# A change to a kernel

A Trainium2 kernel in raw Bass. Each change is traced through the code before it is run; then its result is given, and at the end why.

## The inputs

From the reference program:

~~~python
kernel_name = 'mk_decoder_postln_d4_seqx_r8_d1dc69'
~~~

The reference program's inputs, by name, type and shape:

~~~text
x: float32 [8, 128, 128]
ctx_1024: float32 [8, 128, 128]
mask_Bx1xSxS2_bk1: bool [8, 1, 128, 128]
L0_attn_Wk: float32 [128, 128]
L0_attn_Wv: float32 [128, 128]
L0_attn_Wr: float32 [128, 128]
L0_attn_time_decay: float32 [128]
L0_attn_time_first: float32 [128]
L0_xattn_gamma_media: float32 [128]
L0_xattn_beta_media: float32 [128]
L0_xattn_gamma_lat: float32 [128]
L0_xattn_beta_lat: float32 [128]
L0_xattn_Wq: float32 [128, 1024]
L0_xattn_bq: float32 [1024]
L0_xattn_Wkv: float32 [128, 2048]
L0_xattn_bkv: float32 [2048]
L0_xattn_Wo: float32 [1024, 128]
L0_xattn_bo: float32 [128]
L0_ffn_router_w: float32 [8, 128]
L0_ffn_w13: float32 [8, 128, 512]
L0_ffn_w2: float32 [8, 256, 128]
L1_attn_rot_w: float32 [3, 128]
L1_attn_scale: float32 [1]
L1_attn_bias: float32 []
L1_xattn_Wq: float32 [128, 128]
L1_xattn_bq: float32 [128]
L1_xattn_Wk: float32 [128, 128]
L1_xattn_bk: float32 [128]
L1_xattn_Wv: float32 [128, 128]
L1_xattn_bv: float32 [128]
L1_xattn_Wo: float32 [128, 128]
L1_xattn_bo: float32 [128]
L1_ffn_w_gate: float32 [384, 128]
L1_ffn_w_up: float32 [384, 128]
L1_ffn_w_down: float32 [128, 384]
L2_attn_mix_k: float32 [1, 1, 128]
L2_attn_mix_v: float32 [1, 1, 128]
L2_attn_mix_r: float32 [1, 1, 128]
L2_attn_W_key: float32 [128, 128]
L2_attn_W_value: float32 [128, 128]
L2_attn_W_receptance: float32 [128, 128]
L2_attn_W_output: float32 [128, 128]
L2_attn_time_decay: float32 [16]
L2_attn_time_first: float32 [16]
L2_xattn_wq: float32 [128, 128]
L2_xattn_bq: float32 [128]
L2_xattn_wk: float32 [128, 128]
L2_xattn_bk: float32 [128]
L2_xattn_wv: float32 [128, 128]
L2_xattn_bv: float32 [128]
L2_xattn_wo: float32 [128, 128]
L2_xattn_bo: float32 [128]
L2_ffn_ln1_w: float32 [128]
L2_ffn_ln2_w: float32 [128]
L2_ffn_wq: float32 [128, 128]
L2_ffn_wk: float32 [128, 64]
L2_ffn_wv: float32 [128, 64]
L2_ffn_wo: float32 [128, 128]
L2_ffn_router_w: float32 [128, 8]
L2_ffn_w_gate: float32 [8, 128, 448]
L2_ffn_w_up: float32 [8, 128, 448]
L2_ffn_w_down: float32 [8, 448, 128]
L3_attn_A_log: float32 [64]
L3_attn_WB: float32 [64, 128]
L3_attn_WC: float32 [128, 64]
L3_attn_D: float32 [128]
L3_attn_Wg: float32 [64, 128]
L3_attn_bg: float32 [64]
L3_attn_Wout: float32 [128, 128]
L3_attn_bout: float32 [128]
L3_attn_gamma: float32 [128]
L3_attn_beta: float32 [128]
L3_ffn_router_w: float32 [160, 128]
L3_ffn_expert_bias: float32 [160]
L3_ffn_w_gate: float32 [160, 64, 128]
L3_ffn_w_down: float32 [160, 128, 64]
L3_ffn_w_gate_shared: float32 [64, 128]
L3_ffn_w_down_shared: float32 [128, 64]
~~~

## The kernel

This version passes the check below. Parts that the changes do not touch are left out, as marked.

~~~python
from contextlib import ExitStack
import concourse.bass as bass
from concourse import mybir
F32 = mybir.dt.float32
F32R = mybir.dt.float32r
BF16 = mybir.dt.bfloat16
U8 = mybir.dt.uint8
ALU = mybir.AluOpType
ACT = mybir.ActivationFunctionType
AX = mybir.AxisListType
P = 128
B = 8
T = B * P
HALF = T // 2
HB = B // 2
NH, HD = 16, 8
ROWG = 4
GH = NH // ROWG
XH = 8
E = 8
NE, TOPK = 160, 8
# ... lines 22 to 27 stand in the diff
QMAX = 32767.0
NEG = -1e15
PACK = [
    ("center", P), ("mean", P), ("ident", P),
    ("l0_wk", P), ("l0_wr", P), ("l0_wv", P), ("l0_td", 1),
    ("x0_wq", XH * P), ("x0_wk", XH * P), ("x0_wv", XH * P), ("x0_wo", XH * P),
    ("x0_bq", XH), ("x0_bv", XH), ("x0_bo", 1), ("x0_gm", 1), ("x0_bm", 1), ("x0_gl", 1), ("x0_bl", 1),
    ("m0_router", E),
# ... lines 36 to 44 left out
    ("f2_wv", P), ("f2_wo", P), ("m2_router", E), ("cos", P), ("sin", P),
# ... lines 46 to 57 left out
M2_CH, M2_ROWS = 4, 112
LAYERS = 12
FOLDED = (0, 1, 4, 5, 6, 7, 9, 10)
SUMMED = (2, 3, 8, 11)
RING = 1408
# ... lines 63 to 71 stand in the diff
        sems = {}
        def S(name):
            if name not in sems:
                sems[name] = ctx.enter_context(nc.semaphore(name))
            return sems[name]
        ps = ctx.enter_context(nc.psum_tensor("ps", [P, 8, 512], F32))
        pack = sb("pack", [P, PACK_COLS])
# ... lines 79 to 81 left out
        xT = sb("xT", [P, T])
        ctxT = sb("ctxT", [P, T])
        ctx_tm = sb("ctx_tm", [P, T])
        mask8 = sb("mask8", [P, T], U8)
        maskb = sb("maskb", [P, T], BF16)
        caus = sb("caus", [P, P], BF16)
# ... lines 88 to 93 stand in the diff
        small = sb("small", [P, 64])
        eps5 = small[:, 0:1]
        eps6 = small[:, 1:2]
        eps_down = small[:, 54:55]
        round_up, round_down = small[:, 2:3], small[:, 3:4]
        raw_bo, bo = small[:, 56:60], small[:, 60:64]
        wsum = sb("wsum", [P, B])
        l3_in = sb("l3_in", [P, P])
        ring = sb("ring", [P, 2, RING])
# ... lines 103 to 105 left out
        arena = sb("arena", [P, ARENA])
        def A(lo, *shape):
            n = 1
            for s in shape:
                n *= s
            v = arena[:, lo:lo + n]
            if len(shape) == 2:
                v = v.rearrange("p (a b) -> p a b", a=shape[0])
            elif len(shape) == 3:
                v = v.rearrange("p (a b c) -> p a b c", a=shape[0], b=shape[1])
            elif len(shape) == 4:
                v = v.rearrange("p (a b c d) -> p a b c d", a=shape[0], b=shape[1], c=shape[2])
            return v
        def half(buf, p):
            return buf[:, p * HALF:(p + 1) * HALF]
        def bank(n):
            return ps[:, n, :]
        ident = W("ident")
        def linked(eng, name):
            count = [0]
            def link(ins):
                count[0] += 1
                ins.then_inc(S(name), 1)
                eng.wait_ge(S(name), count[0])
# ... lines 130 to 155 left out
        def norm_scalar(act, tag, eps=None, src=None, down=False, d_bank=2, var_bank=4, ready=None, bias=0.0, rstd=rstd):
            for p in range(2):
                if ready is not None:
                    ready(p)
                elif src is None:
# ... lines 161 to 178 left out
        def fill(n, spare):
            for _ in range(n):
                nc.tensor.matmul(bank(spare), zeros[:, 0:P], zeros[:, :], start=True, stop=True, skip_group_check=True)
# ... lines 182 to 230 left out
        m_lg = A(0, B, E)
        m_e = A(64, B, E)
        m_mx = A(128, B)
        m_ahead = A(192, B * E * E)
        m_rank = A(1216, B, E)
        m_w = A(1280, B, E)
# ... lines 237 to 242 left out
        zeros = sb("zeros", [P, HALF], BF16)
# ... lines 244 to 282 left out
        ones1 = sb("ones1", [1, P])
        ones8 = sb("ones8", [P, GH, 4 * HD])
        q_top = sb("q_top", [1, 8])
# ... lines 286 to 312 left out
        t_top = A(2560, B, TOPK)
        t_s = A(2624, B)
        t_w = A(2688, B, NE)
        t_scaled = A(3968, B, NE)
        t_parts = A(5248, B * SETS * P // 2).bitcast(BF16).rearrange("p (b s c) -> p b s c", b=B, s=SETS)
# ... lines 318 to 323 stand in the diff
        def credited(eng, *names):
            for name in names:
                eng.sem_inc(S(name), CREDIT.get(name, 1))
        WAVES, UNITS = 2 * B, (E * 2 * M0_CH, E * 2 * M2_CH)
        LEFT = {"a_kproj": 2, "a_qproj": 2, "a_q_ready": 2, "a_k_ready": 2, "a_kb0": GH, "a_kb1": GH, "a_vproj": 1, "a_v_ready": 1,
                "a_scores": WAVES, "a_mx": WAVES, "a_z": WAVES, "a_p": WAVES, "a_turned": WAVES,
                "a_pt": WAVES, "a_weighed": B, "a_rec": B, "a_oT": B, "a_rope_k": 0, "a_rope_q": 0,
                "m_logits": 1, "m_lg": 1, "m_e": 1, "m_pad": 1, "m_parts": 3, "m_wturned": 1, "m_wT": 1, "m_spread": 2 * E, "m_xw": 2 * E,
# ... lines 332 to 338 stand in the diff
        def waits(eng, t):
            kind, run = RUN[t]
            def before(name):
                left = LEFT[kind + name]
                return sum(left[0:run]) if isinstance(left, tuple) else run * left
            return lambda name, v: eng.wait_ge(S(kind + name), v + before(name) + CREDIT.get(kind + name, 0))
# ... lines 345 to 352 left out
        def narrow_values_tensor(pe, t, src, first):
            for b in range(B):
                ins = nc.tensor.matmul(ps[:, first + b // HB, (b % HB) * P:(b % HB + 1) * P], src[:, b * P:(b + 1) * P], W(t + "_wv"),
                                       start=True, stop=True, skip_group_check=True)
            ins.then_inc(R(t, "_vproj"), 1)
        def narrow_tensor(pe, t, qsrc, rope, mask, wo, done="y_ready"):
            wait = waits(pe, t)
            mm = nc.tensor.matmul
            if rope:
                for p in range(2):
                    pe.wait_ge(S("f2_h"), p + 1)
                    for first, names, signal in ((4, ("_wk", "_wkr"), "_kproj"), (0, ("_wq", "_wqr"), "_qproj")):
                        for k, name in enumerate(names):
                            ins = mm(bank(first + 2 * k + p), W(t + name), half(qsrc, p), start=True, stop=True)
# ... lines 367 to 372 left out
            def scores(b, v):
                for r in range(2 * v, 2 * v + 2):
                    if mask is not None:
                        rows = mask[:, :] if mask is caus else mask[:, b * P:(b + 1) * P]
                        mm(bank(r), identb[:, :], rows.unsqueeze(1).to_broadcast([P, GH, P]), start=True, stop=False, skip_group_check=True)
# ... lines 378 to 435 left out
        def narrow_spread_scalar(act, t, p):
            waits(act, t)("_k_ready", p + 1)
            for n in range(GH):
                nc.scalar.activation(half(a_kb[:, n, :], p), half(a_k, p), ACT.Copy,
# ... lines 440 to 444 left out
        def narrow_values_scalar(act, t, first):
            waits(act, t)("_vproj", 1)
            act.wait_ge(S("a_zeros"), 1)
            for p in range(2):
                ins = nc.scalar.activation(a_v[:, HB * p:HB * (p + 1), :, 0:HD].rearrange("p b h d -> p (b h) d"),
                                           bank(first + p).rearrange("p (n d) -> p n d", d=HD), ACT.Copy)
            ins.then_inc(R(t, "_v_ready"), 1)
        def narrow_scalar(act, t, rope, scale, bq=None):
# ... lines 453 to 461 left out
            def copies(b, v, w):
                wait("_turned", w + 1)
                nc.scalar.activation(a_pt[:, b % 2, NH // 2 * v:NH // 2 * (v + 1), :],
                                     ps[:, 4:6, :].rearrange("p a (n q) -> p (a n) q", n=4), ACT.Copy).then_inc(R(t, "_pt"), 1)
# ... lines 466 to 472 left out
        def narrow_rope_vector(dve, t):
            wait = waits(dve, t)
            for p in range(2):
                for k, (first, proj, part) in enumerate(((4, "_kproj", "_rope_k"), (0, "_qproj", "_rope_q"))):
                    wait(proj, p + 1)
                    for m, tab in enumerate(("cos", "sin")):
                        nc.vector.tensor_tensor(a_rope[:, k, m, p].rearrange("p (b t) -> p b t", b=HB),
                                                bank(first + 2 * m + p).rearrange("p (b t) -> p b t", b=HB),
                                                W(tab).unsqueeze(1).to_broadcast([P, HB, P]), ALU.mult).then_inc(R(t, part), 1)
# ... lines 482 to 486 left out
        def narrow_vector(dve, t, meanwhile=None):
            wait = waits(dve, t)
            def maxima(v, w):
# ... lines 490 to 495 left out
                nc.vector.tensor_tensor(a_p[:, v], sc, a_mx[:, v].unsqueeze(2).to_broadcast([P, NH // 2, P]),
# ... lines 497 to 517 left out
        def input_high(act, t, src, ready):
            for p in range(2):
                ready(p)
                nc.scalar.activation(half(m_xh, p), half(src, p), ACT.Copy).then_inc(R(t, "_xh"), 1)
# ... lines 522 to 525 left out
        def split_weights(pool, t, slot, areas, count):
            for rows, cols in areas:
                ins = nc.gpsimd.tensor_tensor(m_wh[0:rows, slot, cols], ring[0:rows, slot, cols],
                                              zeros[0:rows, 0:1].to_broadcast([rows, cols.stop - cols.start]), ALU.add)
                ins.then_inc(R(t, "_wh"), 1)
            waits(pool, t)("_wh", count + len(areas))
            for rows, cols in areas:
                ins = nc.gpsimd.tensor_tensor(m_wl[0:rows, slot, cols], ring[0:rows, slot, cols], m_wh[0:rows, slot, cols], ALU.subtract)
            ins.then_inc(R(t, "_split"), 1)
        def hidden_high(act, t, n, p, rows, src):
            waits(act, t)("_hid", n + 1)
            nc.scalar.activation(m_hh[0:rows, p], ps[0:rows, src, :], ACT.Copy).then_inc(R(t, "_hh"), 1)
        def hidden_low(dve, t, n, p, rows, src):
            waits(dve, t)("_hh", n + 1)
            nc.vector.tensor_tensor(m_hl[0:rows, p], ps[0:rows, src, :], m_hh[0:rows, p], ALU.subtract).then_inc(R(t, "_hl"), 1)
        def route_tensor(pe, t, src, spare):
            for b in range(B):
                ins = nc.tensor.matmul(ps[:, 2, b * E:(b + 1) * E], src[:, b * P:(b + 1) * P], W(t + "_router"),
# ... lines 544 to 554 left out
        def route_vector(dve, t, zterm, link):
            V = nc.vector
            waits(dve, t)("_logits", 1)
            lg = ps[:, 2, 0:B * E].rearrange("p (b e) -> p b e", b=B)
            link(V.tensor_reduce(m_mx, lg, AX.X, ALU.max))
            V.tensor_tensor(m_lg, lg, m_mx.unsqueeze(2).to_broadcast([P, B, E]), ALU.subtract).then_inc(R(t, "_lg"), 1)
            waits(dve, t)("_e", 1)
            flat = m_e.rearrange("p b e -> p (b e)")
            for size, col in ((4, 0), (2, 4), (1, 6)):
                two = flat.rearrange("p (g h i) -> p g h i", h=2, i=size)
                rows = m_ahead.rearrange("p (g h i c) -> p g h i c", h=2, i=size, c=E)
                n = B * E // (2 * size)
                for mine, others, ahead in ((0, 1, ALU.is_gt), (1, 0, ALU.is_ge)):
                    ins = V.tensor_tensor(rows[:, :, mine, :, col:col + size],
                                          two[:, :, others, :].unsqueeze(2).to_broadcast([P, n, size, size]),
                                          two[:, :, mine, :].unsqueeze(3).to_broadcast([P, n, size, size]), ahead)
            link(ins)
            link(V.tensor_reduce(m_rank, m_ahead.rearrange("p (b e c) -> p b e c", b=B, c=E)[:, :, :, 0:E - 1], AX.X, ALU.add))
# ... lines 573 to 579 left out
            link(V.tensor_tensor(m_w, m_w, m_d.unsqueeze(2).to_broadcast([P, B, E]), ALU.mult))
            waits(dve, t)("_pad", 1)
            for k in range(3):
                part = m_parts[:, :, k:3 * E:3]
# ... lines 584 to 592 left out
        def mix_tensor(pe, t, CH, ROWS):
# ... lines 594 to 597 left out
            for p in range(2):
                mm(bank(p), zeros[:, 0:P], zeros[:, :], start=True, stop=False, skip_group_check=True)
            def spread(e, p):
                if not isinstance(e, int) or e > 0:
                    wait("_xwl", 2 * e + p)
                mm(bank(spread_bank(e, p)), sel8[:, bass.ds(e * P, P)], half(m_wT, p), start=True, stop=True).then_inc(R(t, "_spread"), 1)
            def weights(slot, at, n, rows=P):
                return m_wh[0:rows, slot, at:at + n], m_wl[0:rows, slot, at:at + n]
            def gate(e, slot, u, n):
                c, p = u // 2, u % 2
                if u == 0:
                    wait("_split", e + 1)
                if not isinstance(n, int) or n >= 1:
                    wait("_silu", n)
# ... lines 612 to 621 left out
            def down(slot, c, p, n, final):
                wait("_hl", n + 1)
                mm3(bank(p), *weights(slot, 2 * CH * ROWS + c * P, P, ROWS), m_hh[0:ROWS, p], m_hl[0:ROWS, p],
                    False, final).then_inc(S("y_ready") if final else R(t, "_down"), 1)
            def body(i, last_pair):
                for slot in range(2):
                    e = 2 * i + slot
                    last_expert = last_pair and slot == 1
                    for u in range(UPE):
                        n = UPE * e + u
                        if u == 0 and not last_expert:
                            spread(e + 1, 0)
                        if u < UPE - 2:
                            gate_up(e, slot, u + 2, n + 2)
                        elif not last_expert:
                            gate_up(e + 1, 1 - slot, u + 2 - UPE, n + 2)
                        down(slot, u // 2, u % 2, n, last_expert and u >= UPE - 2)
                        if u == 1 and not last_expert:
                            spread(e + 1, 1)
# ... lines 641 to 643 left out
            for p in range(2):
                spread(0, p)
            up(0, 0, 0, 0)
            gate_up(0, 0, 1, 1)
            with pe.Fori(0, E // 2 - 1) as i:
                body(i, False)
            body(E // 2 - 1, True)
        def mix_scalar(act, t, CH, ROWS):
            wait = waits(act, t)
            UPE = 2 * CH
            def silu(n, p):
                wait("_gate", n + 1)
                nc.scalar.activation(m_sg[0:ROWS, p], ps[0:ROWS, 2, :], ACT.Silu).then_inc(R(t, "_silu"), 1)
            def weighted_high(e, slot, p):
                wait("_xw", 2 * e + p + 1)
                nc.scalar.activation(half(m_xwh[:, slot], p), bank(spread_bank(e, p)), ACT.Copy).then_inc(R(t, "_xwh"), 1)
            def body(i, last_pair):
                for slot in range(2):
                    e = 2 * i + slot
                    last_expert = last_pair and slot == 1
                    for u in range(UPE):
                        n = UPE * e + u
                        if not (last_expert and u == UPE - 1):
                            wait("_down", n)
                            hidden_high(act, t, n + 1, (u + 1) % 2, ROWS, 3 + (u + 1) % 4)
                        if not (last_expert and u >= UPE - 2):
                            silu(n + 2, u % 2)
                        if u in (0, 2) and not last_expert:
                            weighted_high(e + 1, 1 - slot, u // 2)
            nc.scalar.preload_act_table(ACT.Silu)
# ... lines 674 to 679 left out
            with act.Fori(0, E // 2 - 1) as i:
                body(i, False)
            body(E // 2 - 1, True)
            log_tables()
        def mix_vector(dve, t, src, CH, ROWS):
            wait = waits(dve, t)
            UPE = 2 * CH
            def weighted(e, p):
                wait("_spread", 2 * e + p + 1)
# ... lines 689 to 693 left out
            def hidden(n, u):
                wait("_silu", n + 1)
                wait("_up", n + 1)
                nc.vector.tensor_tensor(ps[0:ROWS, 3 + u % 4, :], m_sg[0:ROWS, u % 2], ps[0:ROWS, 3 + u % 4, :], ALU.mult).then_inc(R(t, "_hid"), 1)
            def body(i, last_pair):
                for slot in range(2):
                    e = 2 * i + slot
                    last_expert = last_pair and slot == 1
                    for u in range(UPE):
                        n = UPE * e + u
                        if not (last_expert and u == UPE - 1):
                            hidden(n + 1, u + 1)
                        if u in (0, 2) and not last_expert:
                            weighted(e + 1, u // 2)
                        hidden_low(dve, t, n, u % 2, ROWS, 3 + u % 4)
                        if u in (1, 3) and not last_expert:
                            weighted_low(e + 1, 1 - slot, u // 2)
# ... lines 711 to 715 left out
            with dve.Fori(0, E // 2 - 1) as i:
                body(i, False)
            body(E // 2 - 1, True)
        def mix_gpsimd(pool, t, src, CH, ROWS):
# ... lines 720 to 727 left out
            with pool.Fori(1, E // 2) as i:
# ... lines 729 to 731 left out
        def mix_load(sp, t, up_in, down_in, CH, ROWS):
            def load(e, slot):
                sp.dma_start(ring[:, slot, 0:2 * CH * ROWS], up_in[bass.ds(e, 1), :, :].rearrange("e p n -> p (e n)")).then_inc(R(t, f"_load{slot}"), 16)
                sp.dma_start(ring[0:ROWS, slot, 2 * CH * ROWS:2 * CH * ROWS + CH * P],
                             down_in[bass.ds(e, 1), :, :].rearrange("e p n -> p (e n)")).then_inc(R(t, f"_load{slot}"), 16)
            load(0, 0)
            load(1, 1)
            with sp.Fori(1, E // 2) as i:
                for slot in range(2):
                    waits(sp, t)("_split", 2 * i + slot - 1)
                    load(2 * i + slot, slot)
        SCALE8 = HD ** -0.5
        @block.sync
        def _(sp):
            def load_piece(n):
                lo = PIECE_ENDS[n - 1] if n else 0
                sp.dma_start(pack[:, lo:PIECE_ENDS[n]], pack_in[:, lo:PIECE_ENDS[n]]).then_inc(S(f"pack_{n}"), 16)
            sp.dma_start(xT[:, :], xT_in).then_inc(S("x_loaded"), 16)
            load_piece(0)
            sp.dma_start(ctxT[:, :], ctxT_in).then_inc(S("ctx_loaded"), 16)
            load_piece(1)
            sp.dma_start(identb[:, :], identb_in).then_inc(S("consts"), 16)
# ... lines 754 to 759 stand in the diff
                load_piece(n)
            sp.dma_start(ctx_tm[:, :], ctx_in).then_inc(S("ctxtm_loaded"), 16)
            mix_load(sp, "m0", m0_up_in, m0_down_in, M0_CH, M0_ROWS)
            waits(sp, "m0")("_split", E)
            mix_load(sp, "m2", m2_up_in, m2_down_in, M2_CH, M2_ROWS)
# ... lines 765 to 776 stand in the diff
            sp.wait_ge(S("stored"), 32)
        @block.tensor
        def _(pe):
            mm = nc.tensor.matmul
            pe.wait_ge(S("filled"), 6)
# ... lines 782 to 834 left out
            def x_scores(b, v, slot):
                if v == 0:
                    pe.wait_ge(S("x0_qs"), b + 1)
                for i in range(4):
                    ins = mm(ps[:, 2 * v + i // 2, (i % 2) * 256:(i % 2 + 1) * 256], x_qs[:, slot, 4 * v + i, :],
                             x_kv[:, bass.ds(b, 1), :, :].rearrange("p o s k -> p (o s k)"), start=True, stop=True, skip_group_check=True)
# ... lines 841 to 858 left out
            def x_body(i, final):
                for k in range(4):
                    w = 4 * i + k
                    x_turn(k % 2, w)
                    if not (final and k >= 2):
# ... lines 864 to 867 left out
            with pe.Fori(0, B // 2 - 1) as i:
# ... lines 869 to 873 left out
            for p in range(2):
                for h in range(XH):
                    ins = mm(bank(p), x_u[:, h, :], half(x_q[:, h, :], p), start=False, stop=(h == XH - 1), skip_group_check=True)
                ins.then_inc(S("y_ready"), 1)
# ... lines 878 to 884 stand in the diff
            residual_norm_tensor(pe, 2)
            narrow_keys_tensor(pe, "x1")
            pe.wait_ge(S("l1_rot"), 1)
            wait_x(pe, 3)
# ... lines 889 to 1043 left out
            ins.then_inc(R("m3", "_logits"), 1)
# ... lines 1045 to 1050 left out
            wait = waits(pe, "m3")
            def weights(j, at):
                at += (j % 4) * 2 * P
                return m_wh[:, j // 4, at:at + P], m_wl[:, j // 4, at:at + P]
            def gate(i, j, p, n):
                if j % 4 == 0 and p == 0:
                    wait("_split", 2 * i + j // 4 + 1)
                if not isinstance(n, int) or n >= 2:
# ... lines 1059 to 1079 stand in the diff
            for p in range(2):
                gate(0, 0, p, p)
            fill(12, 7)
            for s in range(SETS):
                wait("_parts", 2 * SETS + s + 1)
                for b in range(B):
                    ins = nc.tensor.transpose(bankb(4 + s)[:, b * P:(b + 1) * P], t_parts[:, b, s, :], identb[:, :])
                ins.then_inc(R("m3", "_wturned"), 1)
            for p in range(2):
# ... lines 1089 to 1099 stand in the diff
            A_ = nc.scalar.activation
            act.wait_ge(S("filled"), 4)
            piece(act, "l0_td")
            A_(d_e, W("l0_td"), ACT.Exp).then_inc(S("l0_e"), 1)
            for p in range(2):
                act.wait_ge(S("l0_mm"), 2 * p + 2)
                A_(bank(4 + p), bank(4 + p), ACT.Sigmoid).then_inc(S("l0_sig"), 1)
# ... lines 1107 to 1111 left out
            A_(x_m.rearrange("p h d -> p (h d)"), ps[:, 6:8, :].rearrange("p a c -> p (a c)"), ACT.Copy,
# ... lines 1113 to 1115 left out
            A_(x_c, ps[:, 6, 0:XH], ACT.Copy, scale=P ** -0.5).then_inc(S("x0_m"), 1)
            act.wait_ge(S("x0_m"), 2)
            for n in range(0, 2 * XH, 2):
                h, p = n % XH, n // XH
                act.wait_ge(S("x0_qmm"), n + 1)
                A_(half(x_q[:, h, :], p), bank(4 + n % 4), ACT.Identity, bias=x_c[:, h:h + 1]).then_inc(S("x0_q0"), 1)
            def x_exps(v, w, first=False):
                act.wait_ge(S("x0_nm"), w + 1)
                if not first:
                    act.wait_ge(S("x0_turned"), w - 1)
                for i in range(4):
                    A_(x_p[:, v, i, :], ps[:, 2 * v + i // 2, (i % 2) * 256:(i % 2 + 1) * 256], ACT.Exp,
                       bias=x_nm[:, v, i:i + 1], accum_out=x_sum[:, v, i:i + 1]).then_inc(S("x0_p"), 1)
            def x_outputs(b, v, w):
                act.wait_ge(S("x0_weighed"), w + 1)
                A_(x_q[:, 4 * v:4 * v + 4, bass.ds(b * P, P)], bank(6 + v).rearrange("p (h t) -> p h t", h=4),
                   ACT.Copy).then_inc(S("x0_o"), 1)
            def x_body(i, final):
                for k in range(4):
                    w = 4 * i + k
                    act.wait_ge(S("x0_turned"), w + 1)
                    A_(x_pt[:, k % 2, 0, :], bank(4), ACT.Copy).then_inc(S("x0_ptA"), 1)
                    if k > 0:
                        x_outputs(2 * i + (k - 1) // 2, (k - 1) % 2, w - 1)
                    if not (final and k >= 2):
# ... lines 1141 to 1146 left out
            with act.Fori(0, B // 2 - 1) as i:
# ... lines 1148 to 1155 left out
            A_(g_n2, g_n, ACT.Ln).then_inc(S("l1_log"), 1)
            act.wait_ge(S("l1_log"), 1)
            A_(g_n, g_n2, ACT.Exp, scale=-0.5).then_inc(S("l1_root"), 1)
# ... lines 1159 to 1161 left out
            for p in range(2):
                act.wait_ge(S("l1_mm"), 3 * p + 1)
                A_(half(g_q, p), bank(p), ACT.Copy).then_inc(S("l1_qv"), 1)
                act.wait_ge(S("l1_mm"), 3 * p + 3)
                A_(g_v[:, HB * p:HB * (p + 1), :], bank(4 + p).rearrange("p (b d) -> p b d", b=HB), ACT.Copy).then_inc(S("l1_qv"), 1)
            for p in range(2):
                act.wait_ge(S("l1_z"), p + 1)
                A_(g_z[:, HB * p:HB * (p + 1), :], g_z[:, HB * p:HB * (p + 1), :], ACT.Exp).then_inc(S("l1_e"), 1)
            for p in range(2):
                act.wait_ge(S("l1_turned"), p + 1)
                A_(g_pt[:, HB * p:HB * (p + 1), :], bank(p).rearrange("p (b d) -> p b d", b=HB), ACT.Copy).then_inc(S("l1_pt"), 1)
            narrow_values_scalar(act, "x1", 4)
            narrow_spread_scalar(act, "x1", 0)
            for p in range(2):
                act.wait_ge(S("l1_in"), p + 1)
                A_(g_in[:, HB * p:HB * (p + 1)], g_in[:, HB * p:HB * (p + 1)], ACT.Ln).then_inc(S("l1_log"), 1)
                act.wait_ge(S("l1_log"), p + 2)
                A_(g_in[:, HB * p:HB * (p + 1)], g_in[:, HB * p:HB * (p + 1)], ACT.Exp, scale=-0.5).then_inc(S("l1_root"), 1)
# ... lines 1180 to 1185 left out
            A_(q_wT[:, 0:8, :].rearrange("p a k -> p (a k)"), ps[:, 6:8, :].rearrange("p a c -> p (a c)"), ACT.Copy).then_inc(S("f1_wT"), 1)
            A_(q_wT[:, 8, :], ps[:, 2, 0:P], ACT.Copy).then_inc(S("f1_wT"), 1)
            for k, dst in enumerate((q_up, q_gate)):
                for n in range(6):
                    act.wait_ge(S("f1_mm"), 6 * k + n + 1)
                    A_(dst[:, n * HALF:(n + 1) * HALF], bank(2 + n), ACT.Copy).then_inc(S("f1_up_gate"), 1)
            for c in range(3):
                act.wait_ge(S("f1_gq"), c + 2)
                A_(q_sig[:, c * T:(c + 1) * T], q_gate[:, c * T:(c + 1) * T], ACT.Sigmoid).then_inc(S("f1_sig"), 1)
            for m, (scale, bias) in enumerate(((q_i[:, 2:3], round_up), (1.0, round_down))):
                for c in range(3):
                    act.wait_ge(S("f1_up_gate"), 12 + m * (c + 1))
                    A_(q_up[:, c * T:(c + 1) * T], q_up[:, c * T:(c + 1) * T], ACT.Identity, scale=scale, bias=bias).then_inc(S("f1_up_gate"), 1)
# ... lines 1199 to 1203 left out
            A_(r_e, W("l2_td"), ACT.Exp).then_inc(S("l2_decay"), 1)
            A_(r_u, W("l2_tf"), ACT.Exp).then_inc(S("l2_decay"), 1)
            act.wait_ge(S("l2_decay"), 2)
            A_(r_dec, r_e, ACT.Exp, scale=-1.0).then_inc(S("l2_decay"), 1)
            for p in range(2):
                act.wait_ge(S("l2_mm"), 3 * p + 1)
                A_(half(r_ek, p), bank(p), ACT.Exp).then_inc(S("l2_ek"), 1)
            for p in range(2):
                act.wait_ge(S("l2_mm"), 3 * p + 3)
                A_(half(r_sig, p), bank(4 + p), ACT.Sigmoid).then_inc(S("l2_sig"), 1)
# ... lines 1214 to 1233 left out
            A_(s_a, W("l3_alog"), ACT.Exp).then_inc(S("l3_a"), 1)
            for p in range(2):
                act.wait_ge(S("l3_mm"), 2 * p + 1)
                A_(half(s_sig, p)[0:64, :], ps[0:64, 2 + p, :], ACT.Sigmoid, bias=W("l3_bg")[0:64, :]).then_inc(S("l3_sig"), 1)
# ... lines 1238 to 1240 left out
            for p in range(2):
                act.wait_ge(S("e_up"), p + 1)
                A_(half(e_a, p), bank(6 + p), ACT.Gelu_apprx_tanh).then_inc(S("e_act"), 1)
            log_tables()
            folded_norm_scalar(act, 10)
            input_high(act, "m3", xT, lambda p: wait_x(act, 11, p))
            for k in range(3):
                act.wait_ge(S("m3_route"), k + 1)
                A_(t_p[:, 3 * k:min(3 * k + 3, B), :], t_p[:, 3 * k:min(3 * k + 3, B), :], ACT.Sigmoid).then_inc(S("m3_prob"), 1)
            for p in range(2):
                act.wait_ge(S("m3_shared"), p + 1)
                A_(half(t_sh, p)[0:64, :], ps[0:64, 6 + p, :], ACT.Silu).then_inc(S("m3_sact"), 1)
            act.wait_ge(S("m3_route"), 4)
            for b in range(HB):
                A_(t_scaled[:, b, :], t_p[:, b, :], ACT.Copy, scale=t_s[:, b:b + 1]).then_inc(S("m3_prob"), 1)
            waits(act, "m3")("_pad", 1)
            for k in range(3):
# ... lines 1258 to 1279 stand in the diff
            norm_scalar(act, "11")
        @block.vector
        def _(dve):
            V = nc.vector
            link = linked(dve, "dve_step")
# ... lines 1285 to 1291 left out
            def center_rows(w, dst):
                total = wsum[0:w.shape[0], 0:w.shape[1]]
                link(V.tensor_reduce(total, w, AX.X, ALU.add))
                return V.scalar_tensor_tensor(out=dst, in0=total.unsqueeze(2).to_broadcast(list(w.shape)), scalar=-1.0 / P, in1=w,
# ... lines 1296 to 1304 left out
            for p in range(2):
                dve.wait_ge(S("l0_mm"), 2 * p + 1)
                for b in range(HB * p, HB * (p + 1)):
                    ins = V.tensor_tensor_scan(d_s[:, b * P:(b + 1) * P], d_w.to_broadcast([P, P]),
# ... lines 1309 to 1342 left out
            def x_body(i, final):
                for k in range(4):
# ... lines 1345 to 1347 left out
                    if not (final and k == 3):
                        x_normalise((k + 1) % 2, w + 1)
                    if not (final and k >= 2):
# ... lines 1351 to 1355 left out
            with dve.Fori(0, B // 2 - 1) as i:
# ... lines 1357 to 1390 left out
            for p in range(2):
# ... lines 1392 to 1396 left out
                V.tensor_tensor(z, z, mx.unsqueeze(2).to_broadcast([P, HB, P]), ALU.subtract).then_inc(S("l1_z"), 1)
# ... lines 1398 to 1401 left out
            for p in range(2):
# ... lines 1403 to 1405 left out
                link(V.tensor_tensor(av, bank(2 + p).rearrange("p (b d) -> p b d", b=HB),
                                     g_rc[:, HB * p:HB * (p + 1)].unsqueeze(2).to_broadcast([P, HB, P]), ALU.mult))
# ... lines 1408 to 1410 left out
            for p in range(2):
                av = g_av[:, HB * p:HB * (p + 1), :]
                dve.wait_ge(S("l1_root"), p + 2)
                V.tensor_tensor(av, av, g_in[:, HB * p:HB * (p + 1)].unsqueeze(2).to_broadcast([P, HB, P]), ALU.mult).then_inc(S("l1_out"), 1)
# ... lines 1415 to 1421 left out
            def four_bits(b):
# ... lines 1423 to 1426 left out
                elif b == 1:
                    link(V.tensor_scalar(q_sc, q_ab, 1.0 / 7.0, 1e-12, ALU.mult, ALU.max))
                elif b == 2:
                    link(V.reciprocal(q_inv, q_sc))
                elif b == 3:
                    link(V.tensor_tensor(q_w, wts, q_inv.unsqueeze(2).to_broadcast([P, 36, 32]), ALU.mult))
                elif b == 4:
                    link(V.tensor_scalar(q_w, q_w, ROUND, ROUND, ALU.add, ALU.subtract))
                elif b == 5:
                    V.tensor_tensor(q_w, q_w, q_sc.unsqueeze(2).to_broadcast([P, 36, 32]), ALU.mult).then_inc(S("f1_wq"), 1)
# ... lines 1437 to 1503 left out
            for p in range(2):
# ... lines 1505 to 1509 left out
                for b in seqs:
                    ins = V.tensor_tensor_scan(r_sa[:, b, 1:P + 1], r_dec.to_broadcast([P, P]), r_ekv[:, b * P:(b + 1) * P],
                                               0.0, ALU.mult, ALU.add)
                    ins = V.tensor_tensor_scan(r_sb[:, b, 1:P + 1], r_dec.to_broadcast([P, P]),
# ... lines 1514 to 1550 left out
            for p in range(2):
# ... lines 1552 to 1554 left out
                for b in range(HB * p, HB * (p + 1)):
                    V.tensor_tensor_scan(s_st[0:64, b * P:(b + 1) * P], s_a[0:64, :].to_broadcast([64, P]),
# ... lines 1557 to 1563 left out
            input_low(dve, V, "m3", xT)
            waits(dve, "m3")("_logits", 1)
            for k in range(3):
                b0, b1 = 3 * k, min(3 * k + 3, B)
                V.tensor_tensor(t_p[:, b0:b1, :], ps[:, 2 + k, 0:(b1 - b0) * NE].rearrange("p (b e) -> p b e", e=NE),
                                W("m3_bias").unsqueeze(1).to_broadcast([P, b1 - b0, NE]), ALU.add).then_inc(S("m3_route"), 1)
# ... lines 1570 to 1581 left out
            sets = [slice(s * SETE, (s + 1) * SETE) for s in range(SETS)]
# ... lines 1583 to 1585 left out
            for k in range(2):
                for s in range(SETS):
                    waits(dve, "m3")("_parts", SETS * k + s + 1)
                    V.tensor_tensor(t_w[:, :, sets[s]], t_w[:, :, sets[s]], t_parts[:, :, s, k:3 * SETE:3],
                                    ALU.subtract).then_inc(S("m3_route"), 1)
            for s in range(SETS):
                waits(dve, "m3")("_wturned", s + 1)
                V.tensor_copy(t_combT[:, s, :], bankb(4 + s)).then_inc(R("m3", "_wT"), 1)
            def m3_hidden(n, p):
# ... lines 1595 to 1615 stand in the diff
            G = nc.gpsimd
            G.memset(eps5, EPS).then_inc(S("filled"), 1)
            G.memset(eps6, 1e-6).then_inc(S("filled"), 1)
            G.memset(eps_down, EPS * VAR_DOWN).then_inc(S("eps_down"), 1)
            G.memset(round_up, ROUND).then_inc(S("filled"), 1)
            G.memset(round_down, -ROUND).then_inc(S("filled"), 1)
            G.memset(ones1[:, :], 1.0).then_inc(S("filled"), 1)
            G.memset(zeros[:, :], 0.0).then_inc(S("filled"), 1)
# ... lines 1624 to 1626 left out
            def x_queries(b, slot):
                G.tensor_copy(x_qs[:, slot], x_q[:, :, bass.ds(b * P, P)]).then_inc(S("x0_qs"), 1)
            def x_keys_values(b, slot):
                G.tensor_copy(x_kvts[:, slot], x_kvt[:, bass.ds(b, 1), :, :].rearrange("p o s d -> p (o s) d")).then_inc(S("x0_kvts"), 1)
# ... lines 1631 to 1639 left out
            with pool.Fori(1, B // 2) as i:
# ... lines 1641 to 1663 left out
            def m3_split(n, slot):
                waits(pool, "m3")(f"_load{slot}", 8 * (n - slot) + 16)
                split_weights(pool, "m3", slot, [(P, slice(0, 1024))], n)
# ... lines 1667 to 1670 left out
            G.memset(t_parts[:, :, :, :], 0.0).then_inc(R("m3", "_pad"), 1)
            pool.wait_ge(S("m3_route"), 4)
            G.tensor_tensor(t_scaled[:, HB:B, :], t_p[:, HB:B, :], t_s[:, HB:B].unsqueeze(2).to_broadcast([P, HB, NE]),
                            ALU.mult).then_inc(S("m3_prob"), 1)
            with pool.Fori(1, GROUPS) as i:
                for slot in range(2):
                    waits(pool, "m3")("_down", 16 * i + 8 * slot - 8)
                    m3_split(2 * i + slot, slot)
def _pack(i):
    import numpy as np
    f = np.float32
    def rows(w):
        out = np.zeros((P, w.shape[1]), f)
        out[0:w.shape[0]] = w
        return out
    def col(v):
        return rows(v.reshape(-1, 1))
    def doubled(w):
        return np.repeat(w.reshape(P, 8, HD), 2, axis=1).reshape(P, P)
    def swapped(w):
        return w.reshape(P, NH, 2, HD // 2)[:, :, ::-1, :].reshape(P, P)
    by_head = lambda w: w.reshape(P, XH, P)
    turned = lambda w: by_head(w).transpose(2, 1, 0).reshape(P, XH * P)
    n = np.arange(P)
    swap = np.zeros((P, P), f)
    swap[n[0::2], n[1::2]] = 1
    swap[n[1::2], n[0::2]] = -1
    inv_freq = (1.0 / np.power(f(10000.0), np.arange(0, HD, 2, dtype=f) / f(HD), dtype=f)).astype(f)
    ang = np.arange(P, dtype=f)[:, None] * inv_freq[None, :]
    cos = np.tile(np.concatenate([np.cos(ang), np.cos(ang)], 1).T, (NH, 1))
    sin = np.tile(np.concatenate([-np.sin(ang), np.sin(ang)], 1).T, (NH, 1))
    kv = i["L0_xattn_Wkv"]
    rot = i["L1_attn_rot_w"].reshape(3, P // 2, 2)
    natural = lambda w: w.reshape(3, P, P).transpose(1, 0, 2).reshape(P, 3 * P)
    wk2, wv2 = doubled(i["L2_ffn_wk"]), doubled(i["L2_ffn_wv"])
    parts = {
        "center": np.eye(P, dtype=f) - f(1 / P), "mean": np.full((P, P), 1 / P, f), "ident": np.eye(P, dtype=f),
        "l0_wk": i["L0_attn_Wk"].T, "l0_wr": i["L0_attn_Wr"].T, "l0_wv": i["L0_attn_Wv"].T, "l0_td": col(i["L0_attn_time_decay"]),
        "x0_wq": turned(i["L0_xattn_Wq"]), "x0_wk": turned(kv[:, :XH * P]), "x0_wv": turned(kv[:, XH * P:]),
        "x0_wo": i["L0_xattn_Wo"].reshape(XH, P, P).transpose(1, 0, 2).reshape(P, XH * P),
        "x0_bq": i["L0_xattn_bq"].reshape(XH, P).T, "x0_bv": i["L0_xattn_bkv"][XH * P:].reshape(XH, P).T,
# ... lines 1712 to 1714 left out
        "l1_rc": np.repeat(rot[:, :, 0], 2, axis=1).T, "l1_rs": np.repeat(rot[:, :, 1], 2, axis=1).T,
        "l1_scale": np.broadcast_to(i["L1_attn_scale"].reshape(1, 1), (P, 1)),
        "l1_bias": np.broadcast_to(i["L1_attn_bias"].reshape(1, 1), (P, 1)), "swap": swap,
        "headmask": (n[:, None] // HD % GH == n[None, 0:GH]).astype(f),
# ... lines 1719 to 1722 left out
        "l2_td": col(np.repeat(i["L2_attn_time_decay"], HD)), "l2_tf": col(np.repeat(i["L2_attn_time_first"], HD)),
        "l2_wk": i["L2_attn_W_key"].T, "l2_wv": i["L2_attn_W_value"].T, "l2_wr": i["L2_attn_W_receptance"].T, "l2_wo": i["L2_attn_W_output"].T,
        "headsum": (n[:, None] // HD == n[None, :] // HD).astype(f),
# ... lines 1726 to 1735 left out
        "m3_bias": np.broadcast_to(i["L3_ffn_expert_bias"].reshape(1, NE), (P, NE)),
    }
    return np.concatenate([np.asarray(parts[name], f).reshape(P, cols) for name, cols in PACK], axis=1)
def kernel(**inputs):
    import ml_dtypes
    import numpy as np
    import concourse.bacc as bacc
    from concourse.bass_utils import run_bass_kernel_spmd
    i = {k: np.asarray(v) for k, v in inputs.items()}
    bf = ml_dtypes.bfloat16
    feature_major = lambda a: np.ascontiguousarray(a.transpose(2, 0, 1).reshape(P, T))
    token_major = lambda a: np.ascontiguousarray(a.transpose(1, 0, 2).reshape(P, T))
    sel8 = np.zeros((P, E, P), np.float32)
    for e in range(E):
        sel8[3 * e:3 * e + 3, e, :] = 1
    sel160 = np.zeros((P, 20, 2, 64), np.float32)
# ... lines 1752 to 1758 stand in the diff
    m3 = m3.transpose(0, 3, 1, 2, 4).reshape(2 * GROUPS, P, 1024)
    w13, w2 = i["L0_ffn_w13"], i["L0_ffn_w2"]
    chunked = lambda w, ch, rows: w.reshape(E, ch, rows, P).transpose(0, 2, 1, 3).reshape(E, rows, ch * P)
    arrays = {
        "xT_in": feature_major(i["x"]), "ctxT_in": feature_major(i["ctx_1024"]), "ctx_in": token_major(i["ctx_1024"]),
# ... lines 1764 to 1769 stand in the diff
        "m3_in": m3,
    }
    nc = bacc.Bacc("TRN2", target_bir_lowering=False, num_devices=1)
    args = []
    for name, a in arrays.items():
        arrays[name] = a = np.ascontiguousarray(a)
        args.append(nc.dram_tensor(name, a.shape, mybir.dt.from_np(a.dtype), kind="ExternalInput").ap())
    args.append(nc.dram_tensor("out", (P, T), F32, kind="ExternalOutput").ap())
    program(nc, *args)
    r = run_bass_kernel_spmd(nc, [arrays], core_ids=[0])
    return np.ascontiguousarray(r.results[0]["out"].reshape(P, B, P).transpose(1, 2, 0))
~~~

## The check

Each version is built for the chip and then run in the instruction-level simulator with its race detector on. The run must end, and the outputs must be finite and agree with the reference within bounds. A version can fail by a data race, a semaphore race, a deadlock, NaN or inf, wrong values, a read of memory that it has not written, or a refusal by the build. The simulator fills memory that was never written with NaN and refuses most reads of bytes that still belong to an earlier tile.

## Change 1, to the kernel above

~~~diff
--- before.py
+++ after.py
@@ -22,6 +22,7 @@
 GROUPS, CHUNKS = 10, 8
 SETS = 4
 SETE = NE // SETS
+SENT = CHUNKS // 2
 EPS = 1e-5
 VAR_DOWN = 2.0 ** -64
 ROUND = 1.5 * 2.0 ** 23
@@ -63,9 +64,12 @@
 ARENA = 27792
 PARTS = 9600
 PARTS_COLS = 4 * RING + 6 * T + 4 * HALF
-def program(nc, xT_in, ctxT_in, ctx_in, mask_in, pack_in, sel8_in, sel160_in, caus_in, identb_in,
+def chunk_set(j):
+    return 2 * (j % 2) + j // 2 % 2
+def program(nc, xT_in, ctxT_in, ctx_in, mask_in, pack_in, sel8_in, sel160_in, sel80_in, caus_in, identb_in,
             m0_up_in, m0_down_in, m2_up_in, m2_down_in, m3_in, out):
     ctx = ExitStack()
+    m3_comb = nc.dram_tensor("m3_comb", (2 * SETE, T), F32, kind="Internal").ap()
     with ctx:
         def sb(name, shape, dt=F32):
             return ctx.enter_context(nc.sbuf_tensor(name, shape, dt))
@@ -88,6 +92,7 @@
         identb = sb("identb", [P, P], BF16)
         sel8 = sb("sel8", [P, E * P], BF16)
         sel160 = sb("sel160", [P, 20 * P], BF16)
+        sel80 = sb("sel80", [P, 2, 2 * SETE], BF16)
         hsum = sb("hsum", [P, T])
         sq = sb("sq", [P, T])
         rstd = sb("rstd", [P, T])
@@ -318,6 +323,8 @@
         t_combT = A(7296, SETS * T // 2).bitcast(BF16).rearrange("p (s t) -> p s t", s=SETS)
         t_sg = A(23424, 2, HALF)
         t_sh = A(24448, T)
+        t_c = A(0, SENT, T)
+        t_comb = A(25472, T)
         def bankb(n):
             return ps[:, n, :].bitcast(BF16)
         CREDIT = {"a_pt": 1, "m_down": 1}
@@ -332,7 +339,7 @@
                 "m_xwh": 2 * E, "m_xwl": 2 * E,
                 "m_xh": 2, "m_xl": 2, "m_wh": 2 * E, "m_split": E,
                 "m_gate": UNITS, "m_silu": UNITS, "m_up": UNITS, "m_hid": UNITS, "m_hh": UNITS, "m_hl": UNITS, "m_down": (UNITS[0] - 2, UNITS[1] - 2),
-                "m_load0": 16 * E, "m_load1": 16 * E}
+                "m_load0": 16 * E, "m_load1": 16 * E, "m_c0": 0, "m_c1": 0, "m_c2": 0, "m_c3": 0}
         RUN = {"x1": ("a", 0), "x2": ("a", 1), "f2": ("a", 2), "m0": ("m", 0), "m2": ("m", 1), "m3": ("m", 2)}
         def R(t, name):
             return S(RUN[t][0] + name)
@@ -754,6 +761,7 @@
             sp.dma_start(sel8[:, :], sel8_in).then_inc(S("consts"), 16)
             sp.dma_start(caus[:, :], caus_in).then_inc(S("consts"), 16)
             sp.dma_start(sel160[:, :], sel160_in).then_inc(S("consts"), 16)
+            sp.dma_start(sel80[:, :, :].rearrange("p a e -> p (a e)"), sel80_in).then_inc(S("consts"), 16)
             load_piece(2)
             sp.dma_start(mask8[:, :], mask_in).then_inc(S("mask_loaded"), 16)
             for n in range(3, len(PIECES)):
@@ -765,12 +773,29 @@
             waits(sp, "m2")("_split", E)
             def load(n, slot):
                 sp.dma_start(ring[:, slot, 0:1024], m3_in[bass.ds(n, 1), :, :].rearrange("e p n -> p (e n)")).then_inc(R("m3", f"_load{slot}"), 16)
+            def next_load(n, slot):
+                waits(sp, "m3")("_split", n - 1)
+                load(n, slot)
+            def send(i, slot):
+                for k in range(2):
+                    row = SETE * (slot % 2) + 20 * (slot // 2) + 2 * i + k
+                    sp.dma_start(t_c[64 * k:64 * k + 64, slot, :], m3_comb[bass.ds(row, 1), :].to_broadcast([64, T])).then_inc(
+                        R("m3", f"_c{slot}"), 16)
             load(0, 0)
             load(1, 1)
-            with sp.Fori(1, GROUPS) as i:
-                for slot in range(2):
-                    waits(sp, "m3")("_split", 2 * i + slot - 1)
-                    load(2 * i + slot, slot)
+            next_load(2, 0)
+            next_load(3, 1)
+            sp.wait_ge(S("m3_rows_out"), 2)
+            sp.dma_start(m3_comb, t_comb[0:2 * SETE, :]).then_inc(S("m3_stored"), 16)
+            sp.wait_ge(S("m3_stored"), 16)
+            for slot in range(SENT):
+                send(1, slot)
+            with sp.Fori(1, GROUPS - 1) as i:
+                for k in range(2):
+                    next_load(2 * i + 2 + k, k)
+                    for slot in (2 * k, 2 * k + 1):
+                        waits(sp, "m3")("_hid", 16 * i + 4 * slot + 4)
+                        send(i + 1, slot)
             for p in range(2):
                 sp.wait_ge(S("x_ready"), 2 * (LAYERS - 1) + p + 1)
                 sp.dma_start(half(out, p), half(xT, p)).then_inc(S("stored"), 16)
@@ -878,7 +903,7 @@
             residual_norm_tensor(pe, 1)
             fill(9, 6)
             piece(pe, "m0_router")
-            pe.wait_ge(S("consts"), 64)
+            pe.wait_ge(S("consts"), 80)
             wait_x(pe, 2)
             route_tensor(pe, "m0", xT, 32)
             mix_tensor(pe, "m0", M0_CH, M0_ROWS)
@@ -1059,21 +1084,23 @@
                     wait("_hid", n - 1)
                 mm3(bank(2 + p), *weights(j, 0), half(m_xh, p), half(m_xl, p), True, True).then_inc(R("m3", "_gate"), 1)
             def spread(i, j, p):
-                mm(bank(4 + p), sel160[:, bass.ds((10 * (j % 2) + i) * P, P)], half(t_combT[:, j // 2, :], p),
+                mm(bank(4 + p), sel160[:, bass.ds((10 * (j // 4) + i) * P, P)], half(t_combT[:, chunk_set(j), :], p),
                    start=True, stop=True).then_inc(R("m3", "_spread"), 1)
             def down(j, p, n, final):
                 wait("_hl", n + 1)
                 mm3(bank(p), *weights(j, P), m_hh[:, p], m_hl[:, p], False, final).then_inc(S("y_ready") if final else R("m3", "_down"), 1)
-            def body(i, final):
+            def body(i, first, final):
                 for u in range(2 * CHUNKS):
                     n = 2 * CHUNKS * i + u
                     j, p = (u + 3) // 2, (u + 1) % 2
                     if j < CHUNKS:
                         gate(i, j, p, n + 3)
-                        spread(i, j, p)
+                        if j % 2 == 0 or first:
+                            spread(i, j, p)
                     elif not final:
                         gate(i + 1, j - CHUNKS, p, n + 3)
-                        spread(i + 1, j - CHUNKS, p)
+                        if j % 2 == 0:
+                            spread(i + 1, j - CHUNKS, p)
                     down(u // 2, u % 2, n, final and u >= 2 * CHUNKS - 2)
             wait("_xl", 2)
             pe.wait_ge(S("m3_route"), 3)
@@ -1089,11 +1116,16 @@
                 wait("_wT", p + 1)
                 spread(0, 0, p)
             wait("_wT", SETS)
+            for p in range(2):
+                for k in range(2):
+                    ins = mm(ps[0:2 * SETE, 6 + p, :], sel80[:, k, :], half(t_combT[:, 2 + k, :], p), start=(k == 0), stop=(k == 1))
+                ins.then_inc(S("m3_rows"), 1)
             gate(0, 1, 0, 2)
             spread(0, 1, 0)
-            with pe.Fori(0, GROUPS - 1) as i:
-                body(i, False)
-            body(GROUPS - 1, True)
+            body(0, True, False)
+            with pe.Fori(1, GROUPS - 1) as i:
+                body(i, False, False)
+            body(GROUPS - 1, False, True)
             residual_norm_tensor(pe, 11)
         @block.scalar
         def _(act):
@@ -1258,22 +1290,28 @@
                 for s in range(SETS):
                     act.wait_ge(S("m3_route"), 4 + SETS * k + s + 1)
                     A_(t_parts[:, :, s, k:3 * SETE:3], t_w[:, :, s * SETE:(s + 1) * SETE], ACT.Copy).then_inc(R("m3", "_parts"), 1)
-            def m3_silu(n, p):
+            def m3_silu(n, p, kept):
                 waits(act, "m3")("_gate", n + 1)
-                A_(t_sg[:, p], bank(2 + p), ACT.Silu).then_inc(R("m3", "_silu"), 1)
+                A_(bank(2 + p) if kept else t_sg[:, p], bank(2 + p), ACT.Silu).then_inc(R("m3", "_silu"), 1)
             def m3_high(n, p):
                 if not isinstance(n, int) or n >= 2:
                     waits(act, "m3")("_down", n - 1)
                 hidden_high(act, "m3", n, p, P, 6 + p)
             for p in range(2):
-                m3_silu(p, p)
-            for p in range(2):
-                m3_high(p, p)
-                m3_silu(p + 2, p)
-            with act.Fori(1, GROUPS * CHUNKS - 1) as i:
+                m3_silu(p, p, False)
+            for p in range(2):
+                act.wait_ge(S("m3_rows"), p + 1)
+                A_(half(t_comb, p)[0:2 * SETE, :], ps[0:2 * SETE, 6 + p, :], ACT.Copy).then_inc(S("m3_rows_out"), 1)
+            def m3_chunk(c, kept):
                 for p in range(2):
-                    m3_high(2 * i + p, p)
-                    m3_silu(2 * i + p + 2, p)
+                    m3_high(2 * c + p, p)
+                    m3_silu(2 * c + p + 2, p, kept)
+            for c in range(CHUNKS):
+                m3_chunk(c, False)
+            with act.Fori(SENT, CHUNKS // 2 * GROUPS - 1) as i:
+                m3_chunk(2 * i, True)
+                m3_chunk(2 * i + 1, False)
+            m3_chunk(GROUPS * CHUNKS - 2, True)
             for p in range(2):
                 m3_high(2 * (GROUPS * CHUNKS - 1) + p, p)
             log_tables()
@@ -1595,21 +1633,39 @@
                 if not isinstance(n, int) or n >= 2:
                     waits(dve, "m3")("_hl", n - 1)
                 waits(dve, "m3")("_silu", n + 1)
-                waits(dve, "m3")("_spread", n + 1)
+            def m3_spread_hidden(n, p, count):
+                m3_hidden(n, p)
+                waits(dve, "m3")("_spread", count)
                 V.tensor_tensor(bank(6 + p), t_sg[:, p], bank(4 + p), ALU.mult).then_inc(R("m3", "_hid"), 1)
+            def m3_sent_hidden(n, p, slot, i):
+                m3_hidden(n, p)
+                if p == 0:
+                    waits(dve, "m3")(f"_c{slot}", 32 * i)
+                V.tensor_tensor(bank(6 + p), bank(2 + p), half(t_c[:, slot], p), ALU.mult).then_inc(R("m3", "_hid"), 1)
+            def m3_low(n, p):
+                hidden_low(dve, "m3", n, p, P, 6 + p)
+            UNITS0 = 2 * CHUNKS
+            def m3_group(i, final):
+                for u in range(UNITS0):
+                    n = UNITS0 * i + u
+                    v, p = u + 1, 1 - u % 2
+                    if v == UNITS0:
+                        if not final:
+                            m3_spread_hidden(n + 1, p, UNITS0 // 2 * i + UNITS0 // 2 + UNITS0 // 2 + 1)
+                    elif v // 2 % 2:
+                        m3_sent_hidden(n + 1, p, v // 4, i)
+                    else:
+                        m3_spread_hidden(n + 1, p, UNITS0 // 2 * i + UNITS0 // 2 + v // 4 * 2 + p + 1)
+                    m3_low(n, u % 2)
             waits(dve, "m3")("_wT", SETS)
-            m3_hidden(0, 0)
-            m3_hidden(1, 1)
-            hidden_low(dve, "m3", 0, 0, P, 6)
-            m3_hidden(2, 0)
-            hidden_low(dve, "m3", 1, 1, P, 7)
-            with dve.Fori(1, GROUPS * CHUNKS - 1) as i:
-                for p in range(2):
-                    m3_hidden(2 * i + p + 1, 1 - p)
-                    hidden_low(dve, "m3", 2 * i + p, p, P, 6 + p)
-            m3_hidden(2 * GROUPS * CHUNKS - 1, 1)
-            for p in range(2):
-                hidden_low(dve, "m3", 2 * (GROUPS * CHUNKS - 1) + p, p, P, 6 + p)
+            dve.wait_ge(S("m3_rows_out"), 2)
+            m3_spread_hidden(0, 0, 1)
+            for n in range(UNITS0):
+                m3_spread_hidden(n + 1, 1 - n % 2, n + 2)
+                m3_low(n, n % 2)
+            with dve.Fori(1, GROUPS - 1) as i:
+                m3_group(i, False)
+            m3_group(GROUPS - 1, True)
             residual_norm_vector(dve, 11)
         @block.gpsimd
         def _(pool):
@@ -1752,7 +1808,11 @@
     for q in range(20):
         for el in range(2):
             sel160[(2 * q + el) * 3:(2 * q + el) * 3 + 3, q, el, :] = 1
-    pairs = np.array([[20 * (j // 2) + 10 * (j % 2) + g for j in range(CHUNKS)] for g in range(GROUPS)])
+    sel80 = np.zeros((P, 2, 2 * SETE), np.float32)
+    for el in range(SETE):
+        for k in range(2):
+            sel80[3 * el:3 * el + 3, k, SETE * k + el] = 1
+    pairs = np.array([[20 * chunk_set(j) + 10 * (j // 4) + g for j in range(CHUNKS)] for g in range(GROUPS)])
     gate = i["L3_ffn_w_gate"].reshape(NE // 2, P, P).transpose(0, 2, 1)
     down = i["L3_ffn_w_down"].transpose(0, 2, 1).reshape(NE // 2, P, P)
     m3 = np.stack([gate[pairs], down[pairs]], axis=2).reshape(2 * GROUPS, 4, 2, P, P)
@@ -1764,6 +1824,7 @@
         "mask_in": i["mask_Bx1xSxS2_bk1"].reshape(B, P, P).transpose(1, 0, 2).reshape(P, T),
         "pack_in": _pack(i),
         "sel8_in": sel8.reshape(P, E * P).astype(bf), "sel160_in": sel160.reshape(P, 20 * P).astype(bf),
+        "sel80_in": sel80.reshape(P, 4 * SETE).astype(bf),
         "caus_in": np.where(np.tril(np.ones((P, P), bool)), 0.0, -1e30).astype(bf), "identb_in": np.eye(P).astype(bf),
         "m0_up_in": w13, "m0_down_in": chunked(w2, M0_CH, M0_ROWS),
         "m2_up_in": np.concatenate([i["L2_ffn_w_gate"], i["L2_ffn_w_up"]], axis=2), "m2_down_in": chunked(i["L2_ffn_w_down"], M2_CH, M2_ROWS),
~~~

### Trace

1. Hunks in order.
   - SENT = 4; `chunk_set(j)`; a `sel80_in` argument; DRAM `m3_comb` (80 x 1024).
   - SBUF `sel80` [128,2,80] bf16, 320 B per partition.
   - `t_c = A(0, SENT, T)`, columns 0..4095; `t_comb = A(25472, T)`, up to 26496.
   - LEFT entries `m_c0..3` = 0.
   - SP: sel80 load on `consts`; store of rows; sends; reordered loads.
   - PE: `consts` 64 to 80; spreads only for even j after group 0; rows matmul in banks 6, 7.
   - ACT: in-place silu in banks 2, 3; copy of rows; new loop split.
   - DVE: spread or sent hidden units, with counted `_spread`.
   - Host: `sel80`, `pairs`.

2. `consts`: the printed loads are identb, sel8, caus, sel160, sel80, which is 5 x 16 = 80, and PE waits for 80 before m0. sel80 is first used in m3, so it has landed. Whether a left-out line waits on `consts` cannot be seen. The argument order (sel160_in, sel80_in, caus_in) matches the dict order.

3. Index mapping: chunk_set for j = 0..7 is 0,2,1,3,0,2,1,3. `pairs` takes pair 20*set + 10*(j//4) + g, and `spread` uses `sel160` index 10*(j//4)+i with `t_combT[:, chunk_set(j)]`. These agree. Odd j uses sets 2 and 3. `sel80[3*el:3*el+3, k, 40k+el]` sums the three parts of set 2+k into row 40k+el. For slot = j//2, row = 40*(slot%2) + 20*(slot//2) + 2i + k: slot 0 gives set 2, pair i; slot 1 set 3, pair i; slot 2 set 2, pair 10+i; slot 3 set 3, pair 10+i. That matches j = 1,3,5,7. The largest row is 40+20+18+1 = 79, in bounds. The partition halves 64k match the (el, 64) layout of sel160.

4. Does `t_c` overwrite live data? Columns 0..4095 cover t_top, t_s, t_w (2688..3967) and the start of t_scaled. The last printed readers of t_w are ACT's `t_parts` copies. PE waits `_parts` 2*SETS+s+1, up to 12, before the transposes; DVE copies, `_wT` SETS, rows matmul, ACT copy, `m3_rows_out` 2, store, `m3_stored` 16, and only then `send(1, slot)`. The chain covers those reads. t_parts starts at 5248 and t_combT at 7296, both clear. `t_p` has an unseen address, but its printed readers also precede that chain.

5. `t_comb` space: PARTS + PARTS_COLS = 9600 + 5632 + 6144 + 2048 = 23424, where t_sg begins; t_sg ends at 24448, t_sh at 25472, t_comb at 26496, below ARENA 27792. ACT writes only partitions 0:80 and the store reads `t_comb[0:2 * SETE, :]`. Every byte read was written, and all 80 rows of m3_comb are filled before a send.

6. Rows matmul in banks 6, 7: the transposes for s = 2, 3 used those banks. DVE's reads end before `wait("_wT", SETS)`, which precedes the matmul. ACT reads after `m3_rows` p+1. DVE's first write of bank 6 comes after `dve.wait_ge(S("m3_rows_out"), 2)`. No bank conflict. Each bank has its own start/stop pair and output [80,512] fp32, one full bank.

7. Could the start deadlock? PE issues rows before `gate(0, 1, 0, 2)`, which waits `_hid` 1. Hidden 0 needs rows_out 2, silu 1 and spread 1. ACT runs silu 0, 1 (gates issued earlier), then the rows copies, then m3_chunk(0). Nothing in that chain waits on gate 2, so it advances.

8. PE spread counts. Before body: units 0, 1, 2. body(0, first) covers units 3..15, then group 1 j = 0 twice (u = 13, 14), and u = 15 gives j = 9: no spread. Totals: 16 in group 0, 8 per later group, so 8i+8 before group i. DVE waits for 8i+8+2*(v//4)+p+1 on even j. Group 1, v = 1: 16+0+1+1 = 18, right. At v = 16: 8i+17, the first spread of group i+1. Group 0's `n + 2` at n = 15 gives 17, right.

9. ACT's kept flag: m3_chunk(c) runs silu for chunk c+1. c = 0..7 gives chunks 1..8, not kept; group 0 and chunk 8 (j = 0) are spread units. Fori(4, 39): 2i gives odd chunks 9..77 kept; 2i+1 gives even 10..78 not kept. Then m3_chunk(78, True) gives chunk 79. The highs 158, 159 follow. This agrees with DVE's `v // 2 % 2`.

10. Bank 2+p now stays live until hidden. Can the next gate overwrite it? Gate n has `wait("_hid", n - 1)`, so hidden n-2 is finished. The same wait protects bank 4+p for spread n. `t_sg[:, p]` is rewritten by silu n+2 only after m3_high(n), which waits `_hid` n+1. All three are closed by counts.

11. Operand rules: the sent hidden takes one PSUM input (bank 2+p) and one SBUF input; the Trainium skill's PSUM page allows one PSUM tensor input for VectorE. Silu writes fp32 PSUM, which ScalarE may do. DMA touches only SBUF and DRAM.

12. Send refill: send(i+1, slot) waits `_hid` 16i+4*slot+4. The slot's last reader is unit 16i+2*(2*slot+1)+1 = 16i+4*slot+3, count 16i+4*slot+4: exact. First i = 1, slot 0: 20, unit 19. Last: i = 8, slot 3: 144, and send(9). DVE waits `_c{slot}` 32*i; each send adds 32. The DMA page of the Trainium skill warns about a semaphore shared by DMAs in flight; here only the full total is waited on, and the next send starts after that wait has been passed, so no later increment can fill it.

13. Does SP's order starve anything? next_load(n) waits `_split` n-1, the old rule. Loads 2, 3 come before the sends; at i, loads 2i+2 and 2i+3, ending at i = 8 with 18, 19. Load 2i+3 sits behind send(i+1,1), at `_hid` 16i+8, while group i uses weights 2i, 2i+1 already loaded. Pool's split(2i+2) waits `_down` 16i+8, and its load was issued before those sends. Hidden 16i+15 needs `_c3` = 32i from the previous trip. No cycle appears. Pool's splits of 0 and 1 are in left-out lines; they needed no row data before.

14. DVE order: hidden(n+1), low(n), with `_hl` n-1 guarding bank 6+p. PE's gate n+3 needs hidden n+1, which needs low n-1, high n-1, down n-3 at most, all issued earlier. The final trip skips v = 16 and ends with low 159; m3_high 159 waits `_down` 158, and 158 non-final downs exist.

15. Weighing: seven new semaphores and 320 B cannot be totalled from the print. The riskiest access is the refill of `t_c` by send, closed by `waits(sp, "m3")("_hid", 16 * i + 4 * slot + 4)`. No fault was found; the forecast is a pass, with unseen arena addresses, `consts` waits and totals as the remaining risk.

Verdict before the run: it passes the check (chance of passing: 85 in 100).

### Result

The version passed the check. It also gave the right result on a Trainium2 chip.

## Why change 1 passed

A near version deadlocked:

~~~text
DeadlockException: Deadlock detected!
simulate(): machine quiescent with 46 timeline(s) still parked — deadlock:
  core 0 I-156: parked on SemWait { wait: SyncWait { sync_type: semaphore, id: 114, ant_name: Some("m3_rows_out"), wait_mode: sem_ge_imm, wait_value: Some(2), wait_reg: None }, receive_overhead_ns: 0 }
  core 0 I-3609: parked on SemWait { wait: SyncWait { sync_type: semaphore, id: 120, ant_name: Some("m_hid"), wait_mode: sem_ge_imm, wait_value: Some(97), wait_reg: None }, receive_overhead_ns: 29 }
~~~

From that version to this one:

~~~diff
--- before.py
+++ after.py
@@ -1117,9 +1117,9 @@
                 spread(0, 0, p)
             wait("_wT", SETS)
-            gate(0, 1, 0, 2)
             for p in range(2):
                 for k in range(2):
                     ins = mm(ps[0:2 * SETE, 6 + p, :], sel80[:, k, :], half(t_combT[:, 2 + k, :], p), start=(k == 0), stop=(k == 1))
                 ins.then_inc(S("m3_rows"), 1)
+            gate(0, 1, 0, 2)
             spread(0, 1, 0)
             body(0, True, False)
~~~

The easiest place to break was the start of m3. The rows matmul now shares banks 6 and 7 with DVE's hidden units, so DVE must hold back: `dve.wait_ge(S("m3_rows_out"), 2)` stands before `m3_spread_hidden(0, 0, 1)`. On PE, `gate(0, 1, 0, 2)` has n = 2 and waits for `_hid` 1, which is hidden 0.

This version issues the four rows matmuls first, each bank's pair ending in `S("m3_rows")`, and then that gate. ACT can therefore copy both halves, raise `m3_rows_out` to 2 and release DVE.

The near version put `gate(0, 1, 0, 2)` ahead of the loop. PE then waited for hidden 0, DVE for `m3_rows_out`, ACT for `m3_rows`, and PE had not reached the rows. The message fits. I-3609 waits for `m_hid` 97, a base of 96 plus 1; the base includes `M0_CH`, which is not printed, but m2's 64 plus 32 fits `M0_CH` = 2. I-156 waits for `m3_rows_out` 2. Both SP and DVE carry that wait, and the message names no engine; SP is likely from the low number.

The deciding rule comes from the code: an in-order engine must not wait for a result whose chain needs a later instruction of its own. The message confirms it.

The trace in hindsight. The forecast was right. Step 7 decided it: it follows the startup chain and places the rows before the gate that waits for `_hid` 1, exactly the order whose reversal deadlocked. Step 15 named the `t_c` refill as riskiest instead; that count recounts correctly.

Step 13 is false in "needs `_c3` = 32i from the previous trip" for i = 1: that 32 comes from `send(1, slot)` before SP's loop. The wait also sits on unit 16i+14, under `if p == 0`, and covers 16i+15 by order.

Steps 2, 4, 13 (Pool's first splits) and 15 rested partly on left-out lines: `consts` waits, arena addresses, space and semaphore totals. The pass settles these for the check, and the right chip result supports them there.

To carry over. When a new matmul and a new wait are added at the start of a pipelined loop, follow the first unit across the engines and check that no earlier instruction on the producing engine waits for a result gated by that new producer.
